# A change to a kernel

A Trainium2 kernel in Tile. Each change is traced through the code before it is run; then its result is given, and at the end why.

## The inputs

From the reference program:

~~~python
kernel_name = 'mk_adj_resnorm_d2_adj_512_b98d68'
def setup_inputs(seed: int = 0):
    np.random.seed(seed)
    _w = jnp.asarray
    def _rec_inputs():
        import jax
        import jax.numpy as jnp
        _gk = jax.random.key(seed)
        x = -0.0002928 + 1 * jax.random.normal(jax.random.fold_in(_gk, 1), (32, 512, 512), jnp.float32)
        _a = jax.random.bernoulli(jax.random.fold_in(_gk, 2), 0.0625, (512, 512))
        _a = jnp.logical_or(_a, jnp.swapaxes(_a, -1, -2))
        _a = jnp.logical_or(_a, jnp.eye(512, dtype=bool))
        _af = _a.astype(jnp.float32)
        adj = _af
        return x, adj
    x, adj = _rec_inputs()
    def _L0_gnn_setup():
        import jax, jax.numpy as jnp
        import numpy as np
        B, N, D = (4, 2048, 512)
        H, HD = (8, 64)
        key = jax.random.key(seed)
        ks = jax.random.split(key, 6)
        x = jax.random.normal(ks[0], (B, N, D), dtype=jnp.float32)
        adj = (jax.random.uniform(ks[1], (N, N)) < 0.1).astype(jnp.float32)
        adj = jnp.maximum(adj, jnp.eye(N, dtype=jnp.float32))
        s = 0.02
        Wq = jax.random.normal(ks[2], (D, H * HD), dtype=jnp.float32) * s
        Wk = jax.random.normal(ks[3], (D, H * HD), dtype=jnp.float32) * s
        Wv = jax.random.normal(ks[4], (D, H * HD), dtype=jnp.float32) * s
        bq = jnp.zeros((H * HD,), dtype=jnp.float32)
        bk = jnp.zeros((H * HD,), dtype=jnp.float32)
        bv = jnp.zeros((H * HD,), dtype=jnp.float32)
        return {'x': x, 'adj': adj, 'Wq': Wq, 'bq': bq, 'Wk': Wk, 'bk': bk, 'Wv': Wv, 'bv': bv}
    _L0_gnn_all = _L0_gnn_setup()
    _L0_gnn_in = {k: v for k, v in _L0_gnn_all.items() if k in ('Wq', 'bq', 'Wk', 'bk', 'Wv', 'bv', )}
    del _L0_gnn_all
    def _L1_gnn_setup():
        import jax, jax.numpy as jnp
        import numpy as np
        B, N, D, O = (8, 4096, 512, 512)
        key = jax.random.key(seed)
        k1, k2, k3, k4 = jax.random.split(key, 4)
        x = jax.random.normal(k1, (B, N, D), dtype=jnp.float32)
        adj = jax.random.uniform(k2, (N, N), dtype=jnp.float32)
        weight = jax.random.normal(k3, (D, O), dtype=jnp.float32) * 0.02
        bias = jax.random.normal(k4, (O,), dtype=jnp.float32) * 0.02
        return {'x': x, 'adj': adj, 'weight': weight, 'bias': bias}
    _L1_gnn_all = _L1_gnn_setup()
    _L1_gnn_in = {k: v for k, v in _L1_gnn_all.items() if k in ('weight', 'bias', )}
    del _L1_gnn_all
    return {
        "x": x,
        "adj": adj,
        "L0_gnn_Wq": _L0_gnn_in["Wq"],
        "L0_gnn_bq": _L0_gnn_in["bq"],
        "L0_gnn_Wk": _L0_gnn_in["Wk"],
        "L0_gnn_bk": _L0_gnn_in["bk"],
        "L0_gnn_Wv": _L0_gnn_in["Wv"],
        "L0_gnn_bv": _L0_gnn_in["bv"],
        "L1_gnn_weight": _L1_gnn_in["weight"],
        "L1_gnn_bias": _L1_gnn_in["bias"],
    }
~~~

## The kernel

This version passes the check below.

~~~python
from contextlib import ExitStack
import concourse.bass as bass
import concourse.tile as tile
from concourse import mybir
from concourse.masks import make_identity
from concourse._compat import with_exitstack
FP = mybir.dt.float32
FR = mybir.dt.float32r
I32 = mybir.dt.int32
U8 = mybir.dt.uint8
AF = mybir.ActivationFunctionType
ALU = mybir.AluOpType
AX = mybir.AxisListType
EPS = 1e-5
NEG = -1.0e9
P = 128
HD = 64
FACTORS = {1: ("A11", "B11"), 2: ("A12", "B21"), 3: ("S4", "B22"), 4: ("A22", "T4"),
           5: ("S1", "T1"), 6: ("S2", "T2"), 7: ("S3", "T3")}
ORDER = (1, 5, 6, 7, 2, 3, 4)
A_AT = {"A11": 0, "A12": 1, "A21": 2, "S3": 2, "A22": 3, "S1": 4, "S2": 5, "S4": 6}
B_AT = {"B11": 0, "B21": 1, "B12": 2, "T3": 2, "B22": 3, "T1": 4, "T2": 5, "T4": 6}
SQ = 32
XIN = 4
GROUP = 4
BOUND = 1.0e20
def load_row(nc, pool, v, name):
    t = pool.tile([P, v.shape[0]], FP, name=name)
    nc.sync.dma_start(t, bass.AP(tensor=v.tensor, offset=v.offset, ap=[[0, P], [1, v.shape[0]]]))
    return t
def load_col(nc, pool, v, name):
    t = pool.tile([P, v.shape[0] // P], FP, name=name)
    nc.sync.dma_start(t, v.rearrange("(c p) -> p c", p=P))
    return t
def load_weight(pool, w, name, queue):
    t = pool.tile([P, w.shape[0] // P, w.shape[1]], FP, name=name)
    queue.dma_start(t, w.rearrange("(c p) f -> p c f", p=P))
    return t
@with_exitstack
def general_kernel(ctx: ExitStack, tc, x, adj, Wq, bq, Wk, bk, Wv, bv, W1, b1, out):
    nc = tc.nc
    B, N, D = x.shape
    H = Wq.shape[1] // HD
    NB, DB = N // P, D // P
    root = float(HD) ** 0.5
    consts = ctx.enter_context(tc.tile_pool(name="g_consts", bufs=1))
    work = ctx.enter_context(tc.tile_pool(name="g_work", bufs=1))
    psum = ctx.enter_context(tc.tile_pool(name="g_psum", bufs=1, space=bass.MemoryType.PSUM))
    ident = consts.tile([P, P], FP, name="g_ident")
    make_identity(nc, ident)
    eps = consts.tile([P, 1], FP, name="g_eps")
    nc.gpsimd.memset(eps, EPS)
    wq = load_weight(consts, Wq, "g_wq", nc.scalar)
    wk = load_weight(consts, Wk, "g_wk", nc.sync)
    wv = load_weight(consts, Wv, "g_wv", nc.scalar)
    w1 = load_weight(consts, W1, "g_w1", nc.scalar)
    bq_c = load_col(nc, consts, bq, "g_bq")
    bk_c = load_col(nc, consts, bk, "g_bk")
    bv_r = load_row(nc, consts, bv, "g_bv")
    b1_r = load_row(nc, consts, b1, "g_b1")
    adj_s = consts.tile([P, NB, N], FP, name="g_adj")
    nc.sync.dma_start(adj_s, adj.rearrange("(c p) m -> p c m", p=P))
    mask = consts.tile([P, NB, N], FP, name="g_mask")
    nc.vector.tensor_scalar(mask, adj_s, 0.0, NEG * root, op0=ALU.is_equal, op1=ALU.mult)
    def transpose(dst, src):
        for c in range(NB):
            pt = psum.tile([P, NB, P], FP, name="g_pt")
            for m in range(NB):
                nc.tensor.transpose(pt[:, m, :], src[:, c, m * P:(m + 1) * P], ident)
            nc.vector.tensor_copy(dst[:, :, c * P:(c + 1) * P], pt)
    def product(dst, left, right, bias=None, col=None):
        for r in range(NB):
            pm = psum.tile([P, N], FP, name="g_pm")
            for d in range(DB):
                nc.tensor.matmul(pm, left[:, d, r * P:(r + 1) * P], right[:, d, :],
                                 start=(d == 0), stop=(d == DB - 1))
            if bias is not None:
                nc.vector.tensor_add(dst[:, r, :], pm, bias)
            elif col is not None:
                nc.vector.tensor_scalar(dst[:, r, :], pm, col[:, r:r + 1], None, op0=ALU.add)
            else:
                nc.vector.tensor_copy(dst[:, r, :], pm)
    def norm(rows):
        stat = work.tile([P, NB, 2], FP, name="g_stat")
        for c in range(NB):
            st = work.tile([P, nc.vector.BN_STATS_DIM], FP, name="g_bnst")
            nc.vector.bn_stats(st, rows[:, c, :])
            nc.vector.bn_aggr(stat[:, c, :], st)
        rstd = work.tile([P, NB], FP, name="g_rstd")
        nc.scalar.activation(rstd, stat[:, :, 1], AF.Sqrt, bias=eps)
        nc.vector.reciprocal(rstd, rstd)
        for c in range(NB):
            nc.vector.tensor_scalar(rows[:, c, :], rows[:, c, :], stat[:, c, 0:1], rstd[:, c:c + 1],
                                    op0=ALU.subtract, op1=ALU.mult)
    adjT = consts.tile([P, NB, N], FP, name="g_adjT")
    transpose(adjT, adj_s)
    with tc.For_i(0, B, 1) as b:
        rows = work.tile([P, NB, D], FP, name="g_x")
        nc.sync.dma_start(rows, x[bass.ds(b, 1)].rearrange("o (c p) d -> p (o c) d", p=P))
        flip = work.tile([P, NB, N], FP, name="g_flip")
        transpose(flip, rows)
        q = work.tile([P, NB, N], FP, name="g_q")
        k = work.tile([P, NB, N], FP, name="g_k")
        v = work.tile([P, NB, D], FP, name="g_v")
        product(q, wq, flip, col=bq_c)
        product(k, wk, flip, col=bk_c)
        product(v, flip, wv, bias=bv_r)
        for c in range(NB):
            for h in range(H):
                lanes, hp = slice((h % 2) * HD, (h % 2 + 1) * HD), h // 2
                ps = psum.tile([P, N], FP, name="g_ps")
                nc.tensor.matmul(ps, q[lanes, hp, c * P:(c + 1) * P], k[lanes, hp, :], start=True, stop=True)
                neg = work.tile([P, N], FP, name="g_neg")
                nmax = work.tile([P, 1], FP, name="g_nmax")
                total = work.tile([P, 1], FP, name="g_sum")
                nc.vector.tensor_tensor_reduce(neg, ps, mask[:, c, :], scale=-1.0 / root, scalar=3.0e38,
                                               op0=ALU.add, op1=ALU.min, accum_out=nmax)
                e = work.tile([P, 1, N], FP, name="g_e")
                nc.scalar.activation(e[:, 0, :], neg, AF.Exp, bias=nmax, scale=-1.0, accum_out=total)
                pt = psum.tile([P, NB, P], FP, name="g_pt")
                for j in range(NB):
                    nc.tensor.transpose(pt[:, j, :], e[:, 0, j * P:(j + 1) * P], ident)
                et = work.tile([P, NB, P], FP, name="g_et")
                nc.vector.tensor_copy(et, pt)
                po = psum.tile([P, HD], FP, name="g_po")
                for j in range(NB):
                    nc.tensor.matmul(po, et[:, j, :], v[:, j, h * HD:(h + 1) * HD],
                                     start=(j == 0), stop=(j == NB - 1))
                nc.vector.reciprocal(total, total)
                att = work.tile([P, HD], FP, name="g_att")
                nc.vector.tensor_scalar(att, po, total, None, op0=ALU.mult)
                row = rows[:, c, h * HD:(h + 1) * HD]
                nc.vector.tensor_add(row, row, att)
        norm(rows)
        y = work.tile([P, NB, N], FP, name="g_flip")
        product(y, rows, adjT)
        for c in range(NB):
            nc.vector.tensor_add(rows[:, c, :], rows[:, c, :], b1_r)
        z = work.tile([P, NB, D], FP, name="g_v")
        product(z, y, w1)
        nc.vector.tensor_add(rows, rows, z)
        norm(rows)
        nc.sync.dma_start(out[bass.ds(b, 1)].rearrange("o (c p) d -> p (o c) d", p=P), rows)
def gnn_resnorm_kernel(tc, *args):
    nc = tc.nc
    with tc.tile_pool(name="verdict", bufs=1) as keep:
        verdict = keep.tile([1, 1], I32, name="verdict")
        fast_kernel(tc, verdict, *args)
        amiss = nc.values_load(verdict[0:1, 0:1], min_val=0, max_val=1,
                               skip_runtime_bounds_check_because="it is a comparison's result, 0 or 1")
        with tc.If(amiss > 0):
            general_kernel(tc, *args)
@with_exitstack
def fast_kernel(ctx: ExitStack, tc, verdict, x, adj, Wq, bq, Wk, bk, Wv, bv, W1, b1, out):
    nc = tc.nc
    B, N, D = x.shape
    H = Wq.shape[1] // HD
    HP = H // 2
    NB = N // P
    DB = D // P
    assert N == 512 and D == 512 and H * HD == D
    root = float(HD) ** 0.5
    consts = ctx.enter_context(tc.tile_pool(name="consts", bufs=1))
    work = ctx.enter_context(tc.tile_pool(name="work", bufs=2))
    psum = ctx.enter_context(tc.tile_pool(name="psum", bufs=1, space=bass.MemoryType.PSUM))
    ctx.enter_context(tc.manual_schedule())
    def bank(*shape):
        return psum.tile([P, *shape], FP, name="bank", tag="bank", bufs=8)
    X, IN = {}, {}
    half = N // 2
    def load(b):
        X[b] = work.tile([P, NB, D], FP, name="xT" if b == B - 1 > 1 else "xs", bufs=1 if b == B - 1 > 1 else 2)
        nc.sync.dma_start(X[b], x[b].rearrange("(c p) d -> p c d", p=P))
    def load_blocks(b):
        for c in range(NB):
            IN[b, c] = work.tile([P, D], FP, name="xin", bufs=XIN)
            nc.sync.dma_start(IN[b, c], x[b, c * P:(c + 1) * P, :])
    def load_squares(b):
        for d in range(DB):
            IN[b, d] = work.tile([P, N // SQ, SQ], FP, name="xin", bufs=XIN)
            for i in range(P // SQ):
                cols = x[b, :, d * P + i * SQ:d * P + (i + 1) * SQ]
                nc.sync.dma_start(IN[b, d][i * SQ:(i + 1) * SQ, :, :], cols.rearrange("(j r) f -> r j f", r=SQ))
    def load_factors(w, name):
        t = consts.tile([P, 7, 2, half], FP, name=name)
        for s in range(2):
            nc.sync.dma_start(t[:, 2 * s:2 * s + 2, :, :].rearrange("p a c f -> p (a c) f"),
                              w[:, s * half:(s + 1) * half].rearrange("(c p) f -> p c f", p=P))
        return t
    load_blocks(0)
    wq = load_factors(Wq, "wq")
    bq_c = load_col(nc, consts, bq, "bq_c")
    wk = load_factors(Wk, "wk")
    bk_c = load_col(nc, consts, bk, "bk_c")
    adj_s = work.tile([P, NB, N], FP, name="yT", bufs=1)
    nc.sync.dma_start(adj_s, adj.rearrange("(c p) m -> p c m", p=P))
    wv = load_factors(Wv, "wv")
    bv_r = load_row(nc, consts, bv, "bv_r")
    if B > 1:
        load_squares(1)
    load(0)
    w1 = load_factors(W1, "w1")
    b1_r = load_row(nc, consts, b1, "b1_r")
    if B > 1:
        load(1)
    ident = consts.tile([P, P], FP, name="ident")
    make_identity(nc, ident)
    ones = consts.tile([P, P // GROUP], FP, name="ones")
    nc.gpsimd.memset(ones, 1.0)
    eps = consts.tile([P, 1], FP, name="eps")
    nc.gpsimd.memset(eps, EPS)
    sums = consts.tile([P, B * (H // GROUP)], FP, name="sums")
    inverses = consts.tile([P, NB, GROUP], FP, name="inverses")
    nc.gpsimd.memset(inverses, 0.0)
    adjT = consts.tile([P, NB, N], FR, name="adjT")
    inexact = consts.tile([P, NB], FP, name="inexact")
    gap = consts.tile([P, NB, N], U8, name="gap")
    def adjacency(c):
        pt = bank(NB, P)
        for m in range(NB):
            nc.tensor.transpose(pt[:, m, :], adj_s[:, c, m * P:(m + 1) * P], ident)
        block = adjT[:, :, c * P:(c + 1) * P]
        nc.vector.tensor_copy(block, pt)
        cut = work.tile([P, NB, P], FP, name="attT")
        nc.vector.tensor_tensor(cut, pt, block.bitcast(FP), op=ALU.not_equal)
        nc.vector.tensor_reduce(inexact[:, c:c + 1], cut, axis=AX.XY, op=ALU.add)
        nc.vector.tensor_scalar(gap[:, :, c * P:(c + 1) * P], pt, 0.0, None, op0=ALU.is_equal)
    XT, QT, KT, V = {}, {}, {}, {}
    def sum_weights(w, n):
        b11, b21, b12, b22, t1, t2, t4 = (w[:, i, :, :] for i in range(7))
        nc.vector.tensor_sub(*((t1, b12, b11), (b12, b22, b12), (t2, b22, t1), (t4, b21, t2))[n])
    def combine(w, bias):
        for n in range(4):
            sum_weights(w, n)
        width = bias.shape[1] // 2
        nc.vector.tensor_sub(bias[:, width:], bias[:, width:], bias[:, :width])
    def combine_rows(t):
        a11, a12, a21, _, s1, s2, s4 = (t[:, i, :, :] for i in range(7))
        nc.gpsimd.tensor_sub(s2, s1, a11)
        nc.gpsimd.tensor_sub(a21, a11, a21)
        nc.gpsimd.tensor_sub(s4, a12, s2)
    def x_transpose(b, c):
        if c == 0:
            XT[b] = work.tile([P, 7, 2, half], FP, name="xT", bufs=1)
        xt = XT[b]
        pt = bank(2, 2, P)
        for d in range(DB):
            nc.tensor.transpose(pt[:, d // 2, d % 2, :], IN[b, c][:, d * P:(d + 1) * P], ident)
        below, cols = c // 2, slice(c % 2 * P, (c % 2 + 1) * P)
        nc.scalar.activation(xt[:, 2 * below:2 * below + 2, :, cols], pt, AF.Copy)
        if below:
            nc.vector.tensor_add(xt[:, A_AT["S1"], :, cols], pt[:, 1, :, :], xt[:, A_AT["A21"], :, cols])
    def turn_squares(b, d):
        if d == 0:
            XT[b] = work.tile([P, 7, 2, half], FP, name="yT" if b == 1 else "xT", bufs=1)
        xt = XT[b]
        nc.vector.transpose(xt[:, d // 2:d // 2 + 3:2, d % 2, :],
                            IN[b, d].rearrange("p j f -> p (j f)").rearrange("p (a n) -> p a n", a=2))
    def sum_rows(b):
        xt = XT[b]
        if b:
            nc.gpsimd.tensor_add(xt[:, A_AT["S1"], :, :], xt[:, A_AT["A21"], :, :], xt[:, A_AT["A22"], :, :])
        combine_rows(xt)
    def block_product(pm, t, w, i, turned=False):
        left, right = FACTORS[i]
        left, right = t[:, A_AT[left], :, :], w[:, B_AT[right], :, :]
        if turned:
            left, right = right, left
        for r in range(2):
            for d in range(2):
                nc.tensor.matmul(pm[:, r, :], left[:, d, r * P:(r + 1) * P], right[:, d, :],
                                 start=(d == 0), stop=(d == 1))
    def project(b, which, i):
        w, bias, store = {"q": (wq, bq_c, QT), "k": (wk, bk_c, KT), "v": (wv, bv_r, V)}[which]
        values = which == "v"
        if i == 1:
            store[b] = [work.tile([P, NB, half] if values else [P, 2, N], FP, name=which, bufs=3 if values else 2) for _ in range(2)]
        if values:
            c11, c12 = (t[:, 0:2, :] for t in store[b])
            c21, c22 = (t[:, 2:4, :] for t in store[b])
        else:
            c11, c12 = (t[:, :, 0:half] for t in store[b])
            c21, c22 = (t[:, :, half:] for t in store[b])
        pm = bank(2, half)
        block_product(pm, XT[b], w, i, turned=not values)
        add = nc.vector.tensor_add
        if i in (1, 5):
            out_, s = (c11, 0) if i == 1 else (c22, 1)
            if values:
                add(out_, pm, bias[:, None, s * half:(s + 1) * half].to_broadcast([P, 2, half]))
            else:
                for r in range(2):
                    nc.scalar.activation(out_[:, r, :], pm[:, r, :], AF.Identity,
                                         bias=bias[:, 2 * s + r:2 * s + r + 1])
        elif i == 6:
            add(c12, pm, c11)
        elif i == 7:
            add(c21, pm, c12)
            nc.gpsimd.tensor_add(c12, c12, c22)
            nc.gpsimd.tensor_add(c22, c22, c21)
        else:
            into = {2: c11, 3: c12, 4: c21}[i]
            add(into, pm, into)
    def flips(b):
        return [(turn_squares if b else x_transpose, b, c) for c in range(NB)] + [(sum_rows, b)] if b < B else []
    def projections(b):
        if b >= B:
            return []
        units = [(project, b, which, i) for which in "qkv" for i in ORDER]
        for n in (5, 12):
            units[n:n + 4] = units[n + 2:n + 4] + units[n:n + 2]
        return units
    STAT, RSTD, SHIFT, HIGH, LOW = {}, {}, {}, {}, {}
    def statistics(b, which, c):
        if b + which not in STAT:
            STAT[b + which] = work.tile([P, 2 * NB, 2], FP, name="stat", bufs=3)
            RSTD[b + which] = work.tile([P, 2 * NB], FP, name="rstd", bufs=3)
            SHIFT[b + which] = work.tile([P, 2 * NB], FP, name="shift", bufs=3)
        st = work.tile([P, nc.vector.BN_STATS_DIM], FP, name="bnst")
        nc.vector.bn_stats(st, X[b][:, c, :])
        nc.vector.bn_aggr(STAT[b + which][:, which * NB + c, :], st)
    def square_root(t, slots):
        nc.scalar.activation(RSTD[t][:, slots], STAT[t][:, slots, 1], AF.Sqrt, bias=eps)
    def invert_root(t, slots):
        rstd = RSTD[t][:, slots]
        nc.vector.reciprocal(rstd, rstd)
        nc.vector.scalar_tensor_tensor(SHIFT[t][:, slots], STAT[t][:, slots, 0], -1.0, rstd,
                                       op0=ALU.mult, op1=ALU.mult)
    def normalise(t, slot):
        row = X[t - slot // NB][:, slot % NB, :]
        nc.scalar.activation(row, row, AF.Identity, bias=SHIFT[t][:, slot:slot + 1],
                             scale=RSTD[t][:, slot:slot + 1])
    def split(b, d):
        high = HIGH[b, d] = work.tile([P, NB, P], FR, name="high")
        low = LOW[b, d] = work.tile([P, NB, P], FR, name="low")
        cols = X[b][:, :, d * P:(d + 1) * P]
        nc.scalar.activation(high, cols, AF.Copy)
        nc.vector.tensor_sub(low, cols, high.bitcast(FP))
        nc.gpsimd.tensor_add(cols, cols, b1_r[:, None, d * P:(d + 1) * P].to_broadcast([P, NB, P]))
    def store(b, blocks=None):
        for c in blocks or ():
            nc.sync.dma_start(out[b, c * P:(c + 1) * P, :], X[b][:, c, :])
        if blocks is None:
            nc.sync.dma_start(out[b].rearrange("(c p) d -> p c d", p=P), X[b])
    def turn_over(b):
        store(b - 2)
        if b < B - 1:
            load(b)
    YT, MIX = {}, {}
    def aggregate(b, d):
        if d == 0:
            YT[b] = work.tile([P, 7, 2, half], FP, name="yT", bufs=1)
        yt = YT[b]
        pm = bank(2, half)
        parts = [part[:, m, :] for part in (LOW.pop((b, d)), HIGH.pop((b, d))) for m in range(NB)]
        for n, part in enumerate(parts):
            nc.tensor.matmul(pm.rearrange("p a n -> p (a n)"), part, adjT[:, n % NB, :],
                             start=(n == 0), stop=(n == 2 * NB - 1))
        nc.scalar.activation(yt[:, d // 2:d // 2 + 3:2, d % 2, :], pm, AF.Copy)
        if d >= 2:
            nc.vector.tensor_add(yt[:, A_AT["S1"], d % 2, :], pm[:, 1, :], yt[:, A_AT["A21"], d % 2, :])
        if d == DB - 1:
            combine_rows(yt)
    def split_rows(b, c):
        high = HIGH[b, c] = work.tile([P, D], FR, name="high")
        low = LOW[b, c] = work.tile([P, D], FR, name="low")
        row = X[b][:, c, :]
        nc.scalar.activation(high, row, AF.Copy)
        nc.vector.tensor_sub(low, row, high.bitcast(FP))
    def add_bias(b, c):
        nc.gpsimd.tensor_add(X[b][:, c, :], X[b][:, c, :], b1_r)
    def aggregate_rows(b):
        yt = YT[b] = work.tile([P, 7, 2, half], FP, name="yT", bufs=1)
        banks = [bank(2, half) for _ in range(DB)]
        for c in range(NB):
            for d, pm in enumerate(banks):
                for part in (LOW[b, c], HIGH[b, c]):
                    nc.tensor.matmul(pm.rearrange("p a n -> p (a n)"), part[:, d * P:(d + 1) * P], adjT[:, c, :],
                                     start=(c == 0 and part is LOW[b, c]), stop=(c == NB - 1 and part is HIGH[b, c]))
        for d, pm in enumerate(banks):
            block = yt[:, d // 2:d // 2 + 3:2, d % 2, :]
            if d % 2:
                nc.vector.tensor_copy(block, pm)
            else:
                nc.scalar.activation(block, pm, AF.Copy)
            if d >= 2:
                nc.vector.tensor_add(yt[:, A_AT["S1"], d % 2, :], pm[:, 1, :], yt[:, A_AT["A21"], d % 2, :])
        combine_rows(yt)
    def convolve(b, i):
        pm = bank(2, half)
        block_product(pm, YT[b], w1, i)
        x11, x12, x21, x22 = (X[b][:, 2 * r:2 * r + 2, s * half:(s + 1) * half] for r in range(2) for s in range(2))
        if i == 1:
            MIX[b] = work.tile([P, 2, half], FP, name="mix", tag="low")
            nc.scalar.activation(MIX[b], pm, AF.Copy)
        if i in (6, 7):
            nc.vector.tensor_add(MIX[b], pm, MIX[b])
            for block in (x12,) if i == 6 else (x21, x22):
                nc.gpsimd.tensor_add(block, block, MIX[b])
        for block in {1: (x11,), 5: (x12, x22), 2: (x11,), 3: (x12,), 4: (x21,)}.get(i, ()):
            nc.vector.tensor_add(block, pm, block)
    def aggregation(b):
        return [[(f, b, d) for d in range(DB)] if b >= 0 else [] for f in (split, aggregate)]
    def convolution(b):
        return [(convolve, b, i) for i in (1, 2, 5, 6, 7, 3, 4)] if b >= 0 else []
    E, ES, AT, TOTAL, INVERSE = {}, {}, {}, {}, {}
    PAIRS = GROUP // 2
    def scores(b, g):
        later = []
        for hp in range(g * PAIRS, (g + 1) * PAIRS):
            for j in range(NB):
                e = E[b, hp, j] = work.tile([P, 2, N], FP, name="e", bufs=8)
                ps = [bank(N) for _ in range(2)]
                for s in range(2):
                    lanes = slice(s * HD, (s + 1) * HD)
                    keys, queries = KT[b][hp // 2][lanes, hp % 2, :], QT[b][hp // 2][lanes, hp % 2, :]
                    nc.tensor.matmul(ps[s], keys[:, j * P:(j + 1) * P], queries, start=True, stop=True)
                for s in range(2):
                    nc.vector.scalar_tensor_tensor(e[:, s, :], gap[:, j, :], NEG * root, ps[s],
                                                   op0=ALU.mult, op1=ALU.add)
                nc.scalar.activation(e, e, AF.Exp, scale=1.0 / root)
            added = [(add_exponentials, b, hp, j) for j in range(1, NB)]
            if hp % PAIRS:
                later = added
            else:
                run(added)
        return later
    def add_exponentials(b, hp, j):
        if j == 1:
            ES[b, hp] = work.tile([P, 2, N], FP, name="es", bufs=PAIRS)
        nc.gpsimd.tensor_add(ES[b, hp], ES[b, hp] if j > 1 else E[b, hp, 0], E[b, hp, j])
    def attend(b, hp):
        po = bank(N)
        for j in range(NB):
            e = E.pop((b, hp, j))
            for s in range(2):
                h = 2 * (hp % 2) + s
                values = V[b][hp // 2][:, j, h * HD:(h + 1) * HD]
                nc.tensor.matmul(po[s * HD:(s + 1) * HD, :], values, e[:, s, :],
                                 start=(j == 0), stop=(j == NB - 1))
        AT[b, hp] = work.tile([P, N], FP, name="attT")
        nc.scalar.activation(AT[b, hp], po, AF.Copy)
    def add_up(b, g):
        width = P // GROUP
        pm = bank(N)
        for h in range(GROUP):
            es = ES[b, (g * GROUP + h) // 2][:, h % 2, :]
            nc.tensor.matmul(pm[h * width:(h + 1) * width, :], ones, es, start=True, stop=True,
                             tile_position=(0, h * width))
        for hp in range(g * PAIRS, (g + 1) * PAIRS):
            ES.pop((b, hp))
        total = TOTAL[b, g] = work.tile([P, N], FP, name="total", bufs=1)
        at = b * (H // GROUP) + g
        nc.scalar.activation(total, pm, AF.Copy, accum_out=sums[:, at:at + 1])
    def invert(b, g):
        total = TOTAL.pop((b, g))
        pt = bank(NB, GROUP, P // GROUP)
        for c in range(NB):
            nc.tensor.transpose(pt[:, c, :, :], total[:, c * P:(c + 1) * P], ident)
        inverse = INVERSE[b, g] = work.tile([P, NB, GROUP], FP, name="inverse")
        nc.vector.reciprocal(inverse, pt[:, :, :, 0])
        nc.gpsimd.tensor_add(inverses, inverses, inverse)
    def residual(b, hp):
        at = AT.pop((b, hp))
        pt = bank(NB, 2, HD)
        for c in range(NB):
            nc.tensor.transpose(pt[:, c, :, :], at[:, c * P:(c + 1) * P], ident)
        first = 2 * hp % GROUP
        inverse = INVERSE[b, 2 * hp // GROUP][:, :, first:first + 2]
        nc.vector.tensor_mul(pt, pt, inverse[:, :, :, None].to_broadcast([P, NB, 2, HD]))
        cols = X[b][:, :, hp * P:(hp + 1) * P]
        nc.vector.tensor_add(cols, pt.rearrange("p c s d -> p c (s d)"), cols)
        if hp == HP - 1 and b < B - 1:
            for c in range(NB):
                statistics(b, 0, c)
    def judge():
        seen = consts.tile([P, 3], FP, name="seen")
        nc.vector.tensor_reduce(seen[:, 0:1], sums, axis=AX.X, op=ALU.add)
        nc.vector.tensor_reduce(seen[:, 1:2], inverses, axis=AX.XY, op=ALU.add)
        nc.vector.tensor_reduce(seen[:, 2:3], inexact, axis=AX.X, op=ALU.add)
        well = consts.tile([P, 3], FP, name="well")
        nc.vector.tensor_scalar(well[:, 0:2], seen[:, 0:2], BOUND, None, op0=ALU.is_le)
        nc.vector.tensor_scalar(well[:, 2:3], seen[:, 2:3], 0.0, None, op0=ALU.is_equal)
        nc.vector.tensor_mul(well[:, 0:1], well[:, 0:1], well[:, 1:2])
        nc.vector.tensor_mul(well[:, 0:1], well[:, 0:1], well[:, 2:3])
        return well[:, 0:1]
    def run(units):
        for unit in units:
            unit[0](*unit[1:])
    run(flips(0))
    combine(wq, bq_c)
    first = projections(0)
    run(first[:5])
    combine(wk, bk_c)
    run(first[5:9])
    combine(wv, bv_r)
    for c in range(NB):
        adjacency(c)
        run(first[9 + c:10 + c])
    run(first[13:17] + flips(1)[:NB] + first[17:] + flips(1)[NB:])
    def norm(t, which):
        if t - which < 0:
            return []
        lo, hi = which * NB, (which + 1) * NB
        return [(square_root, t, slice(lo, hi)), (invert_root, t, slice(lo, hi))] + [
            (normalise, t, slot) for slot in range(lo, hi)]
    def survey(b):
        return [(statistics, b, 1, c) for c in range(NB)] if b >= 0 else []
    def weighed(units):
        weight = {project: 0.5, aggregate: 0.55, x_transpose: 0.13, convolve: 0.5}
        return [(u, weight.get(u[0], 0.0)) for u in units]
    def units_of(b):
        made, turned = projections(b + 1), flips(b + 2)
        splits, gathered = aggregation(b - 1)
        young, old, seen = norm(b - 1, 0), norm(b - 1, 1), survey(b - 2)
        ready = [(turn_over, b)] if b > 1 else []
        if b == B - 1:
            older = convolution(b - 2)
            units = young[:2]
            for k in range(4):
                units += older[k:k + 1] + young[k + 2:k + 3]
            units += older[4:5] + splits[:1] + older[5:6] + splits[1:2] + older[6:]
            for d in range(DB):
                units += gathered[d:d + 1] + splits[d + 2:d + 3]
            units = weighed(units + seen + old + ready)
            return units, [sum(w for _, w in units)] * 2
        if old:
            both = [[(f, b - 1, slice(0, 2 * NB))] for f in (square_root, invert_root)]
            behind = [seen[:2], seen[2:]] + both + [old[2:4], old[4:] + ready] + [[u] for u in young[2:]]
        else:
            behind = [ready] + [[u] for u in young]
        if b == 0:
            behind = [[]] + [[(sum_weights, w1, n)] for n in range(4)]
        behind += [[] for _ in range(11 - len(behind))] + [splits[:1], [], splits[1:2]]
        units = []
        for k, unit in enumerate(made[:16]):
            units += [unit] + (behind[k] if k < len(behind) else [])
        first = sum(w for _, w in weighed(units))
        values = made[16:]
        units += values[:3] + gathered[:1] + splits[2:3] + gathered[1:2] + values[3:] + splits[3:]
        if b == B - 2 > 0:
            units += [(load, B - 1)]
        units += gathered[2:3] + turned[:1] + gathered[3:]
        convolved = convolution(b - 1) if b < B - 2 else []
        for k in range(7):
            units += convolved[k:k + 1] + turned[k + 1:k + 2]
        units = weighed(units)
        return units, [first, sum(w for _, w in units)]
    GROUPS = H // GROUP
    groups = [(b, g) for b in range(B) for g in range(GROUPS)]
    later = scores(*groups[0])
    for i, (b, g) in enumerate(groups):
        if g == 0:
            units, ends = units_of(b)
            done = 0.0
        def release():
            run(later)
            later.clear()
        def work_until(part):
            nonlocal done
            begin = ends[g - 1] if g else 0.0
            while units and (units[0][1] == 0 or done < begin + (ends[g] - begin) * part - 0.3):
                unit, w = units.pop(0)
                run([unit])
                done += w
                if unit[0] == project and unit[3] == 7:
                    release()
        if i == 0:
            release()
        for hp in range(g * PAIRS, (g + 1) * PAIRS):
            attend(b, hp)
        add_up(b, g)
        if i == len(groups) - 1:
            break
        later = scores(*groups[i + 1])
        if g == 0 and b + 2 < B:
            load_squares(b + 2)
        work_until(0.35)
        invert(b, g)
        work_until(0.6 if g else 0.85)
        for hp in range(g * PAIRS, (g + 1) * PAIRS):
            residual(b, hp)
        work_until(1.0)
        if g == GROUPS - 1:
            run([u for u, _ in units])
        release()
    t = B - 1
    rest, last = convolution(t - 1), convolution(t)
    run(rest[:1])
    invert(t, GROUPS - 1)
    for hp in range(HP - PAIRS, HP):
        residual(t, hp)
    run(rest[1:2])
    for c in range(NB):
        statistics(t, 0, c)
    ahead = norm(t, 0)
    run(ahead[:1] + rest[2:3] + ahead[1:2])
    for c in range(NB):
        run(ahead[2 + c:3 + c] + rest[3 + c:4 + c])
        split_rows(t, c)
    run(rest[3 + NB:])
    aggregate_rows(t)
    for c in range(NB):
        add_bias(t, c)
    halves = {}
    def half_statistics(c, s):
        if c not in halves:
            halves[c] = work.tile([P, 2, nc.vector.BN_STATS_DIM], FP, name="halves", bufs=NB)
        nc.vector.bn_stats(halves[c][:, s, :], X[t][:, c, s * half:(s + 1) * half])
    seen, old = survey(t - 1), norm(t, 1)
    beside = {1: seen[:2], 2: seen[2:], 5: old[:2], 6: old[2:4], 7: old[4:]}
    for unit in last:
        run([unit] + beside.get(unit[2], []))
        if unit[2] == 6:
            well = judge()
        if unit[2] == 7 and t > 0:
            store(t - 1)
        for c, s in {2: ((0, 0), (1, 0)), 3: ((0, 1), (1, 1), (2, 1), (3, 1)), 4: ((2, 0), (3, 0))}.get(unit[2], ()):
            half_statistics(c, s)
            if (c < 2) == (s == 1):
                if t + 1 not in STAT:
                    for table, name, shape in ((STAT, "stat", (2 * NB, 2)), (RSTD, "rstd", (2 * NB,)),
                                               (SHIFT, "shift", (2 * NB,))):
                        table[t + 1] = work.tile([P, *shape], FP, name=name, bufs=3)
                nc.vector.bn_aggr(STAT[t + 1][:, NB + c, :], halves[c])
        ready = {3: (0, 1), 4: (2, 3)}.get(unit[2], ())
        if ready:
            slots = slice(NB + ready[0], NB + ready[1] + 1)
            square_root(t + 1, slots)
            invert_root(t + 1, slots)
            for c in ready:
                normalise(t + 1, NB + c)
                store(t, [c])
    pm = bank(N)
    nc.tensor.matmul(pm[0:1, 0:1], well, ones[:, 0:1], start=True, stop=True)
    nc.vector.tensor_scalar(verdict, pm[0:1, 0:1], P - 0.5, None, op0=ALU.is_lt)
_INS = ["x", "adj", "L0_gnn_Wq", "L0_gnn_bq", "L0_gnn_Wk", "L0_gnn_bk", "L0_gnn_Wv", "L0_gnn_bv",
        "L1_gnn_weight", "L1_gnn_bias"]
def kernel(**inputs):
    import numpy as np
    import concourse.bacc as bacc
    from concourse.bass_utils import run_bass_kernel_spmd
    nc = bacc.Bacc("TRN2", target_bir_lowering=False, num_devices=1)
    arrays, args = {}, []
    for name in _INS:
        a = np.ascontiguousarray(inputs[name])
        arrays[f"in_{name}_dram"] = a
        args.append(nc.dram_tensor(f"in_{name}_dram", a.shape, mybir.dt.from_np(a.dtype), kind="ExternalInput").ap())
    shape = arrays["in_x_dram"].shape
    args.append(nc.dram_tensor("out_dram", shape, FP, kind="ExternalOutput").ap())
    with tile.TileContext(nc) as tc:
        gnn_resnorm_kernel(tc, *args)
    r = run_bass_kernel_spmd(nc, [arrays], core_ids=[0])
    return r.results[0]["out_dram"]
~~~

## The check

Each version is built for the chip and then run in the instruction-level simulator with its race detector on. The run must end, and the outputs must be finite and agree with the reference within bounds. A version can fail by a data race, a semaphore race, a deadlock, NaN or inf, wrong values, a read of memory that it has not written, or a refusal by the build. The simulator fills memory that was never written with NaN and refuses most reads of bytes that still belong to an earlier tile. Tile gives a tile its slot at its first write; tiles of one tag take their slots in the order in which the code first writes them, while other ready work may be reordered; a deadlock over slots is found when the kernel is built.

## Change 1, to the kernel above

~~~diff
--- before.py
+++ after.py
@@ -344,8 +344,7 @@
             nc.sync.dma_start(out[b].rearrange("(c p) d -> p c d", p=P), X[b])
     def turn_over(b):
         store(b - 2)
-        if b < B - 1:
-            load(b)
+        load(b)
     YT, MIX = {}, {}
     def aggregate(b, d):
         if d == 0:
@@ -368,7 +367,7 @@
         nc.scalar.activation(high, row, AF.Copy)
         nc.vector.tensor_sub(low, row, high.bitcast(FP))
     def add_bias(b, c):
-        nc.gpsimd.tensor_add(X[b][:, c, :], X[b][:, c, :], b1_r)
+        nc.vector.tensor_add(X[b][:, c, :], X[b][:, c, :], b1_r)
     def aggregate_rows(b):
         yt = YT[b] = work.tile([P, 7, 2, half], FP, name="yT", bufs=1)
         banks = [bank(2, half) for _ in range(DB)]
@@ -395,7 +394,7 @@
             nc.scalar.activation(MIX[b], pm, AF.Copy)
         if i in (6, 7):
             nc.vector.tensor_add(MIX[b], pm, MIX[b])
-            for block in (x12,) if i == 6 else (x21, x22):
+            for block in (x12,) if i == 6 else (x22, x21):
                 nc.gpsimd.tensor_add(block, block, MIX[b])
         for block in {1: (x11,), 5: (x12, x22), 2: (x11,), 3: (x12,), 4: (x21,)}.get(i, ()):
             nc.vector.tensor_add(block, pm, block)
@@ -497,7 +496,9 @@
     for c in range(NB):
         adjacency(c)
         run(first[9 + c:10 + c])
-    run(first[13:17] + flips(1)[:NB] + first[17:] + flips(1)[NB:])
+    run(first[13:16])
+    later = scores(0, 0)
+    run(first[16:17] + flips(1)[:NB] + first[17:] + flips(1)[NB:] + later)
     def norm(t, which):
         if t - which < 0:
             return []
@@ -512,17 +513,14 @@
     def units_of(b):
         made, turned = projections(b + 1), flips(b + 2)
         splits, gathered = aggregation(b - 1)
-        young, old, seen = norm(b - 1, 0), norm(b - 1, 1), survey(b - 2)
-        ready = [(turn_over, b)] if b > 1 else []
+        young, old, seen = norm(b - 1, 0) if b < B - 1 else [], norm(b - 1, 1), survey(b - 2)
+        ready = [(turn_over, b)] if 1 < b < B - 1 else []
         if b == B - 1:
             older = convolution(b - 2)
-            units = young[:2]
-            for k in range(4):
-                units += older[k:k + 1] + young[k + 2:k + 3]
-            units += older[4:5] + splits[:1] + older[5:6] + splits[1:2] + older[6:]
+            units = older[:2]
             for d in range(DB):
-                units += gathered[d:d + 1] + splits[d + 2:d + 3]
-            units = weighed(units + seen + old + ready)
+                units += gathered[d:d + 1] + splits[d + 2:d + 3] + older[d + 2:d + 3]
+            units = weighed(units + older[DB + 2:] + seen + ready)
             return units, [sum(w for _, w in units)] * 2
         if old:
             both = [[(f, b - 1, slice(0, 2 * NB))] for f in (square_root, invert_root)]
@@ -548,7 +546,6 @@
         return units, [first, sum(w for _, w in units)]
     GROUPS = H // GROUP
     groups = [(b, g) for b in range(B) for g in range(GROUPS)]
-    later = scores(*groups[0])
     for i, (b, g) in enumerate(groups):
         if g == 0:
             units, ends = units_of(b)
@@ -563,10 +560,9 @@
                 unit, w = units.pop(0)
                 run([unit])
                 done += w
-                if unit[0] == project and unit[3] == 7:
-                    release()
-        if i == 0:
-            release()
+                if unit[0] == (project if b < B - 1 else convolve):
+                    if b == B - 1 or unit[3] == 7:
+                        release()
         for hp in range(g * PAIRS, (g + 1) * PAIRS):
             attend(b, hp)
         add_up(b, g)
@@ -577,12 +573,14 @@
             load_squares(b + 2)
         work_until(0.35)
         invert(b, g)
-        work_until(0.6 if g else 0.85)
+        work_until((0.6 if b != B - 2 else 1.0) if g else 0.85)
         for hp in range(g * PAIRS, (g + 1) * PAIRS):
             residual(b, hp)
         work_until(1.0)
         if g == GROUPS - 1:
             run([u for u, _ in units])
+            if b == B - 2:
+                run(norm(b, 0) + aggregation(b)[0][:2])
         release()
     t = B - 1
     rest, last = convolution(t - 1), convolution(t)
@@ -590,7 +588,10 @@
     invert(t, GROUPS - 1)
     for hp in range(HP - PAIRS, HP):
         residual(t, hp)
-    run(rest[1:2])
+    old, seen = norm(t - 1, 1), survey(t - 1)
+    run(old[:1] + rest[1:2] + old[1:])
+    if t > 1:
+        store(t - 2)
     for c in range(NB):
         statistics(t, 0, c)
     ahead = norm(t, 0)
@@ -599,23 +600,24 @@
         run(ahead[2 + c:3 + c] + rest[3 + c:4 + c])
         split_rows(t, c)
     run(rest[3 + NB:])
-    aggregate_rows(t)
     for c in range(NB):
         add_bias(t, c)
+    run(seen[:2])
+    aggregate_rows(t)
     halves = {}
     def half_statistics(c, s):
         if c not in halves:
             halves[c] = work.tile([P, 2, nc.vector.BN_STATS_DIM], FP, name="halves", bufs=NB)
         nc.vector.bn_stats(halves[c][:, s, :], X[t][:, c, s * half:(s + 1) * half])
-    seen, old = survey(t - 1), norm(t, 1)
-    beside = {1: seen[:2], 2: seen[2:], 5: old[:2], 6: old[2:4], 7: old[4:]}
+    old = norm(t, 1)
+    beside = {1: seen[2:], 2: old[:2], 5: old[2:3], 6: old[3:5], 7: old[5:]}
     for unit in last:
         run([unit] + beside.get(unit[2], []))
-        if unit[2] == 6:
+        if unit[2] == 2:
             well = judge()
         if unit[2] == 7 and t > 0:
             store(t - 1)
-        for c, s in {2: ((0, 0), (1, 0)), 3: ((0, 1), (1, 1), (2, 1), (3, 1)), 4: ((2, 0), (3, 0))}.get(unit[2], ()):
+        for c, s in {2: ((0, 0), (1, 0)), 3: ((2, 1), (3, 1), (0, 1), (1, 1)), 4: ((2, 0), (3, 0))}.get(unit[2], ()):
             half_statistics(c, s)
             if (c < 2) == (s == 1):
                 if t + 1 not in STAT:
~~~

### Trace

Step 1. The hunks in order.
- `turn_over`: `load(b)` becomes unconditional. Touches `X`, tag `xs`.
- `add_bias`: moves from GpSimd to VectorE.
- `convolve`: the GpSimd adds for i = 7 run x22, then x21.
- Prologue: `scores(0, 0)` goes between `first[13:16]` and `first[16:17]`; its deferred adds are run at the end. Tags `e`, `es`, `bank`.
- `units_of`: `young` is empty and there is no `turn_over` at b = B-1. The units there interleave `gathered`, `splits` and `older`. Tags `yT`, `high`, `low`.
- The initial `later = scores(*groups[0])` is removed, and so is the `i == 0` release.
- `work_until`: release now also follows a `convolve` at b = B-1.
- Loop: at b = B-2 the part becomes 1.0, and after the leftovers `norm(b, 0)` and two splits are run.
- Tail: the second norm of batch t-2 and `store(t - 2)` are added, `add_bias` goes before `aggregate_rows`, and `seen`, `old`, `judge` and the half-statistics order move.

Step 2. `turn_over`. B = 32. `ready` exists only for 1 < b < 31, so `load(31)` comes only from the `b == B - 2` unit. `X[31]` is loaded once, in tag `xT`, after `made` has read `XT[31]`. The now unconditional `load(b)` alters nothing.

Step 3. `add_bias` on VectorE: SBUF operands, fp32, `[P, 512]`, legal. The x21/x22 swap concerns disjoint blocks.

Step 4. Is K complete at the early `scores(0, 0)`? `projections(0)` after its two rotations is q1 q5 q6 q7 q2 k1 k5 q3 q4 k6 k7 k2 v1 v5 k3 k4 v6 v7 v2 v3 v4. The adjacency loop runs indices 9 to 12, and `first[13:16]` is v5, k3, k4. Q, K and all four columns of `gap` are written by then. Eight `e` tiles meet `bufs=8`, and `es` takes two of two.

Step 5. Are the deferred adds run twice? `run(... + later)` does not clear the list. At i = 0 the loop does `attend` and `add_up`, then rebinds `later = scores(*groups[1])` before any `work_until`. No `release()` sees the old list. `add_up(0, 0)` finds `ES[0, 1]` finished in code order.

Step 6. The end of b = 30. `residual(30, 3)` runs `statistics(30, 0, c)` because 30 < 31. Then `norm(30, 0)` reads `STAT[30]` slots 0 to 3, all written. `split(30, 0)` and `split(30, 1)` follow and take both slots of `high` and of `low` (work default `bufs=2`).

Step 7. The unit order at b = 31. `older = convolution(29)` has i = 1, 2, 5, 6, 7, 3, 4; `gathered` is `aggregate(30, 0..3)`; `splits` is `split(30, 0..3)`, of which `splits[d + 2:d + 3]` takes 2 and 3. The list is:
conv1, conv2, agg0, split2, conv5, agg1, split3, conv6, agg2, conv7, agg3, conv3, conv4.
Before the change every conv preceded agg0.

Step 8. Does `MIX[29]` get a slot? Its tag is `low`, and `LOW[30, 0]` and `LOW[30, 1]` hold both. Its ScalarE write in conv1 waits for agg0's matmuls. TensorE reaches these after conv1 and conv2, whose results go to two of eight banks, and both parts for agg0 were written at b = 30. TensorE needs nothing from ScalarE there, so this wait ends.

Step 9. What does agg0 do to `yT`? `YT[b] = work.tile([P, 7, 2, half], FP, name="yT", bufs=1)` has one slot. `YT[29]` was written during b = 30, where `convolved` is empty because b < B-2 is false. All its convolutions are therefore the seven `older` units. `block_product(pm, YT[b], w1, i)` reads `YT[29]` up to conv4, the last unit of step 7. The first write of `YT[30]` is `nc.scalar.activation(yt[:, d // 2:d // 2 + 3:2, d % 2, :], pm, AF.Copy)` in agg0. It needs `YT[29]` released, that is, conv5, conv6, conv7, conv3 and conv4 all finished.

Step 10. Can TensorE run ahead to conv4 while ScalarE waits? `tc.manual_schedule()` covers the code. If it keeps each engine's code order, ScalarE stands at agg0's write. Behind it on ScalarE is split2's `nc.scalar.activation(high, cols, AF.Copy)`. The Trainium skill's TensorE page says matmuls start and complete in program order and only weight loads are pulled ahead. TensorE can do agg0, conv5, agg1 and conv6, but agg2 multiplies `HIGH[30, 2]`, which that waiting ScalarE activation has to write. ScalarE's queue is strict FIFO by the ScalarE queue rule on the PSUM page. conv7, conv3 and conv4 stand behind agg2 on TensorE.
The cycle: agg0's write of `YT[30]` waits for conv4; conv4 waits for agg2 on TensorE; agg2 waits for split2's `high`; that waits behind agg0's write on ScalarE.

Step 11. Does another order or slot break the cycle? `XT[1]` and `adj_s`, the other users of `yT`, are long gone, and none of them adds a slot. The group boundary does not put conv4 ahead of agg0, since `units.pop(0)` keeps the list order. Even with ready work reordered, more stands in the way: conv7's `MIX` chain begins with a write on ScalarE, and agg0's PSUM bank is held throughout. The printed order puts the release of a single slot after the request for it, and under code order nothing can break the cycle of step 10.

Step 12. `release()` on convolve at b = 31 only runs the deferred adds of the next group, then clears. Harmless.

Step 13. The tail. `norm(30, 1)` reads `STAT[30]` slots 4 to 7, written by `seen = survey(29)` among the units of b = 31; then `store(29)`. `survey(30)` fills `STAT[31]` slots 4 to 7 before `old[:2]` at i = 2. All seven `rest` units precede `aggregate_rows`, so `yT` is respected there. `add_bias` comes after `split_rows` in code order, so high and low keep the unbiased row. `judge` at i = 2 has all its sums. For i = 3 the order (2,1), (3,1), (0,1), (1,1) still aggregates rows 0 and 1 after both halves, and rows 2 and 3 at i = 4.

Step 14. Weighing. The scores move, the tail and the norms appear sound. The one fault is the single `yT` slot: `aggregate(30, 0)` asks for it with five convolutions of batch 29 outstanding, and TensorE and ScalarE then close a cycle. It depends on no timing, and the slot analysis at build should meet it before any number is computed. The forecast is a deadlock.

Verdict before the run: it deadlocks (chance of passing: 3 in 100).

### Result

The version deadlocked.

~~~text
DeadlockException: Deadlock detected!
Tile yT_18081 (needed by I-18091, InstActivation from kernel.py::358) is waiting for a slot of tag 'yT' (without tag= or offset=, a tile's tag is its name) of pool 'work' (bufs=1); all of that tag's slots are held by yT_17850.
If the tiles on a line above must be live at the same time, raise bufs= for their tag or give some of them another tag.
  line 653, in kernel: with tile.TileContext(nc) as tc:
~~~

## Trying a fix

Steps 9 and 10 found this: I-18091 is the ScalarE copy in aggregate(30, 0), yT_18081 is YT[30], and yT_17850, holding the one slot (bufs=1), is YT[29]. The repair puts all convolutions first and leaves one low slot for MIX[29] by splitting only one column block early.

~~~diff
--- before.py
+++ after.py
@@ -518,8 +518,8 @@
         if b == B - 1:
             older = convolution(b - 2)
-            units = older[:2]
+            units = older[:6] + splits[1:2] + older[6:]
             for d in range(DB):
-                units += gathered[d:d + 1] + splits[d + 2:d + 3] + older[d + 2:d + 3]
-            units = weighed(units + older[DB + 2:] + seen + ready)
+                units += gathered[d:d + 1] + splits[d + 2:d + 3]
+            units = weighed(units + seen + ready)
             return units, [sum(w for _, w in units)] * 2
         if old:
@@ -581,5 +581,5 @@
             run([u for u, _ in units])
             if b == B - 2:
-                run(norm(b, 0) + aggregation(b)[0][:2])
+                run(norm(b, 0) + aggregation(b)[0][:1])
         release()
     t = B - 1
~~~

Every read of YT[29] now precedes the first write of YT[30]. LOW[30, 0] and MIX[29] fill the two low slots; split(30, 1) follows conv7, after which MIX[29] is free. Later splits each follow the aggregation that frees their slots. No memory is added. The tail keeps its order: split_rows there still waits on aggregate_rows matmuls, now with the bias adds behind it on VectorE, but TensorE has banks enough. A hidden slot cycle there is the main risk. Chance of passing: 85 in 100.

The patched version passed the check.

The run confirms the unit order at b = 31 together with one early split, though not on a chip. It does not show that each hunk is needed. The patch cures the slot cycle and gives up two parts of the change: aggregations between convolutions of batch 29, and `split(30, 1)` at the end of b = 30. The early `scores(0, 0)` and the reordered tail stay.

## Why change 1 failed

The one-slot rule comes from the code and the message: a `bufs=1` tile can be written only when every use of the tile holding the slot can finish without that write. ScalarE's order, by contrast, is inferred from `tc.manual_schedule()`.

Before the change, all seven units of `older` preceded the first unit of `gathered`, and `MIX[29]` was created ahead of all four splits of batch 30. That order protected both `yT` and `low`.

On a chip. The build stops while the instructions are being ordered, so no program exists and nothing reaches a chip.

The trace in hindsight. The forecast was right, by the true cause. Step 9 decided it, with the unit list of step 7 and the cycle of step 10. One side remark is false: step 11, "more stands in the way: conv7's `MIX` chain begins with a write on ScalarE". That write is in conv1, ahead of aggregate 0's copy, and step 8 had already shown that its wait ends.

Step 10 rested on a guess about `manual_schedule()`, marked by "If it keeps each engine's code order"; the result agrees with it but does not name that order. The result settles which slot blocks: `yT`, not `low`. The tail and the early `scores(0, 0)` were not run in the failing version; the patched version keeps them and passes. The trace named no second fault, and the run showed none.

To carry over. When units of two batches are interleaved and each batch owns a tile of a `bufs=1` tag, check that every use of the old tile either precedes the first write of the new one or can finish without waiting for that write. After reordering, recount the other tags whose tiles now live longer, as `high` and `low` do here.
